# Limiting how many indirect feature-scatter DMAs the GpSimd queue has outstanding while edge features are placed into slots

A Trainium2 kernel in raw Bass, reviewed for correctness before it was run.

## The reference

~~~python
import numpy as np
import jax
import jax.numpy as jnp
def _softmax(x, axis=-1):
    return jax.nn.softmax(x, axis=axis)
def _gelu(x):
    return jax.nn.gelu(x, approximate=True)
def _silu(x):
    return jax.nn.silu(x)
def _sigmoid(x):
    return jax.nn.sigmoid(x)
def _layernorm(x, axis=-1, eps=1e-05):
    m = jnp.mean(x, axis=axis, keepdims=True)
    v = jnp.var(x, axis=axis, keepdims=True)
    return (x - m) / jnp.sqrt(v + eps)
def _scatter_add(tgt, idx, src, axis=0):
    return tgt.at[idx].add(src)
def _segment_sum(src, seg, n):
    return jax.ops.segment_sum(src, seg, n)
kernel_name = 'mk_gnn_resnorm_d4_gnn_r16_336a2b'
def setup_inputs(seed: int=0):
    np.random.seed(seed)
    _w = jnp.asarray
    def _rec_inputs():
        import jax
        import jax.numpy as jnp
        _gk = jax.random.key(seed)
        x = -0.000202 + 1 * jax.random.normal(jax.random.fold_in(_gk, 1), (6250, 64), jnp.float32)
        _s = jax.random.randint(jax.random.fold_in(_gk, 2), (100000,), 0, 6250, jnp.int32)
        _d = jax.random.randint(jax.random.fold_in(_gk, 3), (100000,), 0, 6250, jnp.int32)
        _loop = jnp.arange(6250, dtype=jnp.int32)
        src = jnp.concatenate([_s, _d, _loop])
        dst = jnp.concatenate([_d, _s, _loop])
        _o = jnp.argsort(dst, stable=True)
        src = src[_o]
        dst = dst[_o]
        edge_attr_64 = -9.77346e-05 + 0.999888 * jax.random.normal(jax.random.fold_in(_gk, 12), (206250, 64), jnp.float32)
        return (x, src, dst, edge_attr_64)
    x, src, dst, edge_attr_64 = _rec_inputs()
    def _L0_gnn_setup():
        import jax, jax.numpy as jnp
        import numpy as np
        NUM_NODES = 6250
        NUM_HYPEREDGES = 12500
        NNZ = 75000
        IN_DIM = 64
        HID_DIM = 64
        OUT_DIM = 64
        def _hypergraph_conv(x, node_idx, edge_idx, D_inv, B_inv, W, b):
            xt = x @ W
            e = B_inv[:, None] * jax.ops.segment_sum(xt[node_idx], edge_idx, num_segments=NUM_HYPEREDGES)
            out = D_inv[:, None] * jax.ops.segment_sum(e[edge_idx], node_idx, num_segments=NUM_NODES)
            return out + b
        key = jax.random.key(seed)
        k1, k2, k3, k4, k5, k6, k7, k8 = jax.random.split(key, 8)
        x = jax.random.normal(k1, (NUM_NODES, IN_DIM), dtype=jnp.float32)
        node_idx = jax.random.randint(k2, (NNZ,), 0, NUM_NODES, dtype=jnp.int64)
        edge_idx = jax.random.randint(k3, (NNZ,), 0, NUM_HYPEREDGES, dtype=jnp.int64)
        hyperedge_index = jnp.stack([node_idx, edge_idx], axis=0)
        s1 = 1.0 / np.sqrt(IN_DIM)
        s2 = 1.0 / np.sqrt(HID_DIM)
        W1 = jax.random.uniform(k4, (IN_DIM, HID_DIM), jnp.float32, -s1, s1)
        b1 = jax.random.uniform(k5, (HID_DIM,), jnp.float32, -s1, s1)
        W2 = jax.random.uniform(k6, (HID_DIM, OUT_DIM), jnp.float32, -s2, s2)
        b2 = jax.random.uniform(k7, (OUT_DIM,), jnp.float32, -s2, s2)
        return {'x': x, 'hyperedge_index': hyperedge_index, 'W1': W1, 'b1': b1, 'W2': W2, 'b2': b2}
    _L0_gnn_all = _L0_gnn_setup()
    _L0_gnn_in = {k: v for k, v in _L0_gnn_all.items() if k in ('W1', 'b1', 'W2', 'b2')}
    del _L0_gnn_all
    def _L1_gnn_setup():
        import jax, jax.numpy as jnp
        import numpy as np
        N_NODES = 3125
        N_EDGES = 50000
        D = 64
        H = 128
        key = jax.random.key(seed)
        ks = jax.random.split(key, 8)
        s = 0.05
        return {'nodes': jax.random.normal(ks[0], (N_NODES, D), jnp.float32), 'edges': jax.random.normal(ks[1], (N_EDGES, D), jnp.float32), 'We1': jax.random.normal(ks[2], (3 * D, H), jnp.float32) * s, 'be1': jnp.zeros((H,), jnp.float32), 'We2': jax.random.normal(ks[3], (H, D), jnp.float32) * s, 'be2': jnp.zeros((D,), jnp.float32), 'Wn1': jax.random.normal(ks[4], (2 * D, H), jnp.float32) * s, 'bn1': jnp.zeros((H,), jnp.float32), 'Wn2': jax.random.normal(ks[5], (H, D), jnp.float32) * s, 'bn2': jnp.zeros((D,), jnp.float32), 'senders': jax.random.randint(ks[6], (N_EDGES,), 0, N_NODES, jnp.int32), 'receivers': jax.random.randint(ks[7], (N_EDGES,), 0, N_NODES, jnp.int32)}
    _L1_gnn_all = _L1_gnn_setup()
    _L1_gnn_in = {k: v for k, v in _L1_gnn_all.items() if k in ('We1', 'be1', 'We2', 'be2', 'Wn1', 'bn1', 'Wn2', 'bn2')}
    del _L1_gnn_all
    def _L2_gnn_setup():
        import jax, jax.numpy as jnp
        import numpy as np
        N_NODES = 6250
        key = jax.random.key(seed)
        ks = jax.random.split(key, 11)
        d_in, d_out = (64, 64)
        n_edges = 100000
        x = jax.random.normal(ks[0], (N_NODES, d_in), dtype=jnp.float32)
        edge_index = jax.random.randint(ks[1], (2, n_edges), 0, N_NODES, dtype=jnp.int64)
        s = 1.0 / np.sqrt(d_in)
        return {'x': x, 'edge_index': edge_index, 'W_key': jax.random.normal(ks[2], (d_in, d_out), dtype=jnp.float32) * s, 'b_key': jax.random.normal(ks[3], (d_out,), dtype=jnp.float32) * s, 'W_query': jax.random.normal(ks[4], (d_in, d_out), dtype=jnp.float32) * s, 'b_query': jax.random.normal(ks[5], (d_out,), dtype=jnp.float32) * s, 'W_value': jax.random.normal(ks[6], (d_in, d_out), dtype=jnp.float32) * s, 'b_value': jax.random.normal(ks[7], (d_out,), dtype=jnp.float32) * s, 'W_skip': jax.random.normal(ks[8], (d_in, d_out), dtype=jnp.float32) * s, 'b_skip': jax.random.normal(ks[9], (d_out,), dtype=jnp.float32) * s}
    _L2_gnn_all = _L2_gnn_setup()
    _L2_gnn_in = {k: v for k, v in _L2_gnn_all.items() if k in ('W_key', 'b_key', 'W_query', 'b_query', 'W_value', 'b_value', 'W_skip', 'b_skip')}
    del _L2_gnn_all
    def _L3_gnn_setup():
        import jax, jax.numpy as jnp
        import numpy as np
        N_NODES = 12500
        EMBED_DIM = 64
        N_EDGES = 312500
        def _lightgcn_forward(x, edge_index):
            n = x.shape[0]
            loop = jnp.arange(n, dtype=edge_index.dtype)
            row = jnp.concatenate([edge_index[0], loop])
            col = jnp.concatenate([edge_index[1], loop])
            w = jnp.ones(row.shape[0], dtype=x.dtype)
            deg = jax.ops.segment_sum(w, row, num_segments=n)
            inv_deg = 1.0 / (deg + 1e-08)
            w = w * inv_deg[row]
            deg2 = jax.ops.segment_sum(w, row, num_segments=n)
            inv_sqrt = jnp.where(deg2 > 0, jax.lax.rsqrt(deg2 + 1e-08), 0.0)
            w = inv_sqrt[row] * w * inv_sqrt[col]
            h = jax.ops.segment_sum(w[:, None] * x[col], row, num_segments=n)
            return h
        key = jax.random.key(seed)
        k1, k2 = jax.random.split(key)
        x = jax.random.normal(k1, (N_NODES, EMBED_DIM), dtype=jnp.float32)
        edge_index = jax.random.randint(k2, (2, N_EDGES), 0, N_NODES, dtype=jnp.int64)
        return {'x': x, 'edge_index': edge_index}
    _L3_gnn_all = _L3_gnn_setup()
    _L3_gnn_in = {k: v for k, v in _L3_gnn_all.items() if k in ()}
    del _L3_gnn_all
    return {'x': x, 'src': src, 'dst': dst, 'edge_attr_64': edge_attr_64, 'L0_gnn_W1': _L0_gnn_in['W1'], 'L0_gnn_b1': _L0_gnn_in['b1'], 'L0_gnn_W2': _L0_gnn_in['W2'], 'L0_gnn_b2': _L0_gnn_in['b2'], 'L1_gnn_We1': _L1_gnn_in['We1'], 'L1_gnn_be1': _L1_gnn_in['be1'], 'L1_gnn_We2': _L1_gnn_in['We2'], 'L1_gnn_be2': _L1_gnn_in['be2'], 'L1_gnn_Wn1': _L1_gnn_in['Wn1'], 'L1_gnn_bn1': _L1_gnn_in['bn1'], 'L1_gnn_Wn2': _L1_gnn_in['Wn2'], 'L1_gnn_bn2': _L1_gnn_in['bn2'], 'L2_gnn_W_key': _L2_gnn_in['W_key'], 'L2_gnn_b_key': _L2_gnn_in['b_key'], 'L2_gnn_W_query': _L2_gnn_in['W_query'], 'L2_gnn_b_query': _L2_gnn_in['b_query'], 'L2_gnn_W_value': _L2_gnn_in['W_value'], 'L2_gnn_b_value': _L2_gnn_in['b_value'], 'L2_gnn_W_skip': _L2_gnn_in['W_skip'], 'L2_gnn_b_skip': _L2_gnn_in['b_skip']}
def reference(x, src, dst, edge_attr_64, L0_gnn_W1, L0_gnn_b1, L0_gnn_W2, L0_gnn_b2, L1_gnn_We1, L1_gnn_be1, L1_gnn_We2, L1_gnn_be2, L1_gnn_Wn1, L1_gnn_bn1, L1_gnn_Wn2, L1_gnn_bn2, L2_gnn_W_key, L2_gnn_b_key, L2_gnn_W_query, L2_gnn_b_query, L2_gnn_W_value, L2_gnn_b_value, L2_gnn_W_skip, L2_gnn_b_skip):
    import jax
    import jax.numpy as jnp
    def _L0_gnn_ref(x, hyperedge_index, W1, b1, W2, b2):
        import jax, jax.numpy as jnp
        import numpy as np
        NUM_NODES = 6250
        NUM_HYPEREDGES = 12500
        NNZ = 75000
        IN_DIM = 64
        HID_DIM = 64
        OUT_DIM = 64
        def _hypergraph_conv(x, node_idx, edge_idx, D_inv, B_inv, W, b):
            xt = x @ W
            e = B_inv[:, None] * jax.ops.segment_sum(xt[node_idx], edge_idx, num_segments=NUM_HYPEREDGES)
            out = D_inv[:, None] * jax.ops.segment_sum(e[edge_idx], node_idx, num_segments=NUM_NODES)
            return out + b
        node_idx = hyperedge_index[0]
        edge_idx = hyperedge_index[1]
        ones = jnp.ones((node_idx.shape[0],), dtype=x.dtype)
        D = jax.ops.segment_sum(ones, node_idx, num_segments=NUM_NODES)
        B = jax.ops.segment_sum(ones, edge_idx, num_segments=NUM_HYPEREDGES)
        D_inv = jnp.where(D > 0, 1.0 / D, 0.0)
        B_inv = jnp.where(B > 0, 1.0 / B, 0.0)
        h = jax.nn.relu(_hypergraph_conv(x, node_idx, edge_idx, D_inv, B_inv, W1, b1))
        y = _hypergraph_conv(h, node_idx, edge_idx, D_inv, B_inv, W2, b2)
        return y
    def _L1_gnn_ref(nodes, edges, We1, be1, We2, be2, Wn1, bn1, Wn2, bn2, senders, receivers):
        import jax, jax.numpy as jnp
        import numpy as np
        N_NODES = 3125
        N_EDGES = 50000
        D = 64
        H = 128
        edge_in = jnp.concatenate([edges, nodes[receivers], nodes[senders]], axis=-1)
        h = jax.nn.relu(edge_in @ We1 + be1)
        new_edges = h @ We2 + be2
        agg = jax.ops.segment_sum(new_edges, receivers, num_segments=nodes.shape[0])
        node_in = jnp.concatenate([agg, nodes], axis=-1)
        h2 = jax.nn.relu(node_in @ Wn1 + bn1)
        new_nodes = h2 @ Wn2 + bn2
        return new_nodes
    def _L2_gnn_ref(x, edge_index, W_key, b_key, W_query, b_query, W_value, b_value, W_skip, b_skip):
        import jax, jax.numpy as jnp
        import numpy as np
        N_NODES = 6250
        k = x @ W_key + b_key
        q = x @ W_query + b_query
        v = x @ W_value + b_value
        src = edge_index[0]
        dst = edge_index[1]
        gate = jax.nn.sigmoid(k[dst] + q[src])
        msg = gate * v[src]
        agg = jax.ops.segment_sum(msg, dst, num_segments=N_NODES)
        return agg + x @ W_skip + b_skip
    def _L3_gnn_ref(x, edge_index):
        import jax, jax.numpy as jnp
        import numpy as np
        N_NODES = 12500
        EMBED_DIM = 64
        N_EDGES = 312500
        def _lightgcn_forward(x, edge_index):
            n = x.shape[0]
            loop = jnp.arange(n, dtype=edge_index.dtype)
            row = jnp.concatenate([edge_index[0], loop])
            col = jnp.concatenate([edge_index[1], loop])
            w = jnp.ones(row.shape[0], dtype=x.dtype)
            deg = jax.ops.segment_sum(w, row, num_segments=n)
            inv_deg = 1.0 / (deg + 1e-08)
            w = w * inv_deg[row]
            deg2 = jax.ops.segment_sum(w, row, num_segments=n)
            inv_sqrt = jnp.where(deg2 > 0, jax.lax.rsqrt(deg2 + 1e-08), 0.0)
            w = inv_sqrt[row] * w * inv_sqrt[col]
            h = jax.ops.segment_sum(w[:, None] * x[col], row, num_segments=n)
            return h
        return _lightgcn_forward(x, edge_index)
    edge_index = jnp.stack([src, dst])
    x = _layernorm(x + _L0_gnn_ref(x, edge_index, L0_gnn_W1, L0_gnn_b1, L0_gnn_W2, L0_gnn_b2), axis=-1)
    x = _layernorm(x + _L1_gnn_ref(x, edge_attr_64, L1_gnn_We1, L1_gnn_be1, L1_gnn_We2, L1_gnn_be2, L1_gnn_Wn1, L1_gnn_bn1, L1_gnn_Wn2, L1_gnn_bn2, src, dst), axis=-1)
    x = _layernorm(x + _L2_gnn_ref(x, edge_index, L2_gnn_W_key, L2_gnn_b_key, L2_gnn_W_query, L2_gnn_b_query, L2_gnn_W_value, L2_gnn_b_value, L2_gnn_W_skip, L2_gnn_b_skip), axis=-1)
    x = _layernorm(x + _L3_gnn_ref(x, edge_index), axis=-1)
    return x
_drawn_inputs = setup_inputs
def setup_inputs(seed=0):
    import zlib
    import numpy as np
    out = dict(_drawn_inputs(seed))
    spreads = {'L1_gnn_be1': (0.0, 0.1),
     'L1_gnn_be2': (0.0, 0.1),
     'L1_gnn_bn1': (0.0, 0.304),
     'L1_gnn_bn2': (0.0, 0.1)}
    factors = {'edge_attr_64': 2.799, 'L0_gnn_W1': 47.009, 'L0_gnn_b1': 2.72, 'L2_gnn_b_skip': 4.83}
    for name, (base, spread) in spreads.items():
        noise = np.random.default_rng([zlib.crc32(name.encode()), seed]).standard_normal(out[name].shape)
        drawn = base * np.exp(spread * noise) if base else spread * noise
        out[name] = jnp.asarray(drawn.astype(out[name].dtype))
    for name, factor in factors.items():
        out[name] = (out[name] * factor).astype(out[name].dtype)
    return out
~~~

## The kernel before

This version passed the check below.

Parts that the change does not touch are left out, as marked.

~~~python
import concourse.bass as bass
from concourse import mybir
from contextlib import ExitStack
N = 6250
E = 206250
D = 64
H = 128
P = 128
NB = -(-N // P)
NP = NB * P
FULL = N // NB
REST = N - FULL * NB
GROUP = 7
STEPS = NB // GROUP
EP = 125
ET = E // EP
WT = 36
WE = WT * P
STRIDE = 10
SAMPLES = ET // STRIDE
EVEN = P - 16
SLOTS = P
FROWS = NB * NB * SLOTS
FCH = 4
FT = WT // FCH
CH = 7
NC = NB // CH
HALVES = ((0, 4), (4, 7))
RING = 7
UNITS_P = 2 * NB
BANK_BLOCKS = ((0, 1), (2, 3), (4, 5), (6,))
NB4 = -(-NB // 4) * 4
RB = 3
RCH = RB * WT
CHUNKS_R = -(-NB // RB)
EPS = 1e-5
DEG_EPS = 1e-8
def build(nc, x, src, dst, feat, W1, b1, W2, b2, We1, be1, We2, be2, Wn1, bn1, Wn2, bn2,
# ... lines 39 to 43 left out
    ARENA = 147 * 1024
    ALU = mybir.AluOpType
    ACT = mybir.ActivationFunctionType
    AX = mybir.AxisListType
    ctx = ExitStack()
    with ctx:
        def sb(name, shape, dt=f32):
            return ctx.enter_context(nc.sbuf_tensor(name, shape, dt))
        def sem(name):
            return ctx.enter_context(nc.semaphore(name))
        W_TAB = [D + 1, D + 1, D, D, H, D, D]
        tab = [nc.dram_tensor(f"tab{k}", (NP, w), f32, kind="Internal").ap()
               for k, w in enumerate([D + 1, D + 1, D, D, H, D, D])]
        tab_src = {4: nc.dram_tensor("tab_l1_src", (NP, H), f32, kind="Internal").ap(),
                   5: nc.dram_tensor("tab_l2_src", (NP, H), f32, kind="Internal").ap()}
        acc = [nc.dram_tensor(f"acc{k}", (NP + P, w), f32, kind="Internal").ap() for k, w in enumerate(W_TAB)]
        cnt_t = nc.dram_tensor("cnt_t", (NC, P, NB * CH * P), bf16, kind="Internal").ap()
        cnt_s = nc.dram_tensor("cnt_s", (NB, P, NB * P), bf16, kind="Internal").ap()
        deg_rows = nc.dram_tensor("deg_rows", (NP, 1), f32, kind="Internal").ap()
        feat_slot = nc.dram_tensor("feat_slot", (FROWS, D), f32, kind="Internal").ap()
        slot_rows = nc.dram_tensor("slot_rows", (NB, 2 * NB, P), bf16, kind="Internal").ap()
        arena = sb("arena", [P, ARENA // 4])
        taken = {}
        def carve(kb, n, dt=f32, parts=P):
            a = int(kb * 256)
            size = {f32: 4, i32: 4, bf16: 2}[dt] * n
            b = a + -(-size // 4)
# ... lines 71 to 73 left out
        XA = sb("XA", [P, NB, D + 2])
        XR = XA[:, :, 0:D]
        AG = carve(26, NB * H)
        NW = carve(51, NB * H).rearrange("p (b f) -> p b f", b=NB)
        NV = carve(76, NB * H).rearrange("p (b f) -> p b f", b=NB)
        TB = carve(101, NB * (D + 1))
        SK = sb("SK", [P, NB, D])
        st = sb("st", [P, 8, NB])
        SUM, VAR, BDEG, DDEG, BINV, DINV, SCL, TMP = range(8)
# ... lines 83 to 100 left out
        XT = carve(114, NB * P)
        AT = carve(76, NB * P)
# ... lines 103 to 137 left out
        SD = sb("SD", [P, NB * 2 * NB], bf16)
# ... lines 139 to 142 left out
        spare_room = SK[:, :, :].rearrange("p b f -> p (b f)")
        fwin = [spare_room[:, i * FT * D:(i + 1) * FT * D] for i in range(2)]
        sidx_w = spare_room[:, 2 * FT * D:2 * FT * D + NB * WT].bitcast(i32)
        srcw = carve(26, NB * WT, i32)
        dstw = carve(33, NB * WT, i32)
# ... lines 148 to 177 left out
        ND = carve(68, CH * (D + 1))
# ... lines 179 to 197 left out
        PAIRS = (0, 2, 4, 5)
# ... lines 199 to 201 left out
        PS = ctx.enter_context(nc.psum_tensor("PS", [P, 8 * 512], f32))
# ... lines 203 to 258 left out
        fwin_in = [sem(f"fwin_in{i}") for i in range(2)]
        feat_put = [sem(f"feat_put{i}") for i in range(2)]
        placed_ready = sem("placed_ready")
        total_made = sem("total_made")
# ... lines 263 to 328 left out
        WEIGHTS = 16 * 25
        LIN = ["l0a", "l0b", "l1pq", "l1h", "l2"]
        UNITS = {"l0a": 7, "l0b": 7, "l1pq": 13, "l1h": 7, "l2": 13}
# ... lines 332 to 338 left out
        CHUNKS = -(-NB // 4)
        def chunk_nodes(c):
            return slice(c * 4 * P, min(NB, c * 4 + 4) * P)
        PRODUCTS = [1, 2, 3, 6]
        SOURCES = [1, 3, 6]
        TAB_STORES = [16, 32, 48, 64, 32, 64, 80]
        ON_V = (2, 5)
        ON_A = tuple(c for c in range(NC) if c not in ON_V)
        SLOT_PASSES = [4, 5]
        FAST = list(range(7))
        GB = NB * NC
        GENERAL = [k for k in range(7) if k not in FAST] or list(range(7))
        OWN_STEPS = [4, 4, 4, 4, 7, 5, 4]
        TILES = {k: ET * sum(j < k for j in GENERAL) for k in range(7)}
        DONE = {k: sum(j < k for j in GENERAL) + 1 for k in range(7)}
        VSTEPS = {k: ET * sum(OWN_STEPS[j] for j in GENERAL if j < k) for k in range(7)}
        BY_DST = [True, False, True, False, True, True, False]
        nodes = lambda ap: ap.rearrange("(p b) f -> p (b f)", p=P)
        def later(w, c, n):
            return not isinstance(w, int) or w * NC + c >= n
        def load_windows(eng, of, to):
            eng.wait_ge(start_ready, 1)
# ... lines 361 to 381 left out
        def _(sp):
# ... lines 383 to 416 left out
            for i in range(NC):
                z = feat_slot[i * (FROWS // NC):(i + 1) * (FROWS // NC), :].rearrange("(p r) f -> p r f", p=P)
                sp.dma_start(z, zero[:, 0:D].rearrange("p (a f) -> p a f", a=1).to_broadcast((P, FROWS // NC // P, D)))\
                    .then_inc(filled[int(i > 0)], 16)
            sp.wait_ge(rows_kept, NB)
            sp.dma_start(slot_rows.rearrange("w k s -> k w s"), rowsT.rearrange("k (w s) -> k w s", w=NB))\
# ... lines 423 to 462 left out
            def slots(k):
# ... lines 464 to 470 left out
                def load(w):
                    if k == 4:
                        for h in range(2):
                            sp.wait_ge(feat_put[h], w * (FCH // 2 * FT * 16) + FCH // 2 * FT * 16)
                    for c in range(NC):
                        if not isinstance(w, int):
                            sp.wait_ge(pre_made, w * NC + (m * GB + c + 1 - NC))
                        for kk, to in ((0, selS[c]), (1, selT[c])):
# ... lines 479 to 506 left out
                        sp.dma_start(ft[:, :], ftv[:, bass.ts(t, 1), :].rearrange("p a f -> p (a f)")).then_inc(ft_in, 16)
                sp.wait_ge(added[k], 16 * ET)
                sp.dma_start(AG[:, 0:NB * w], nodes(acc[k][0:NP, :])).then_inc(agg_in_general, 16)
            with sp.If(fast):
                layer0()
            with sp.If(1 - fast):
                for k in range(4):
                    sp.wait_ge(tab_ready, k + 1)
                    if k < 2:
                        sp.dma_start(nodes(tab[k]), TB).then_inc(tab_stored_g, 16)
                    else:
                        sp.dma_start(tab[k].rearrange("(p b) f -> p b f", p=P), NW[:, :, 0:D]).then_inc(tab_stored_g, 16)
                    general(k)
            for k in range(4, 7):
                w = W_TAB[k]
                sp.wait_ge(tab_ready, k + 1)
                if k == 4:
                    sp.dma_start(nodes(tab[4]), NW[:, :, :].rearrange("p b f -> p (b f)")).then_inc(tab_stored, 16)
                    sp.dma_start(nodes(tab_src[4]), NV[:, :, :].rearrange("p b f -> p (b f)")).then_inc(tab_stored, 16)
                elif k == 5:
                    sp.dma_start(tab[5].rearrange("(p b) f -> p b f", p=P), NW[:, :, 0:D]).then_inc(tab_stored, 16)
                    sp.dma_start(nodes(tab_src[5]), NV[:, :, :].rearrange("p b f -> p (b f)")).then_inc(tab_stored, 16)
                else:
                    sp.dma_start(tab[k].rearrange("(p b) f -> p b f", p=P), NW[:, :, 0:D]).then_inc(tab_stored, 16)
                if k in FAST:
                    with sp.If(fast):
                        (slots if k in SLOT_PASSES else product)(k)
                    with sp.If(1 - fast):
                        general(k)
                else:
                    general(k)
            sp.wait_ge(out_ready, 1)
            sp.dma_start(out[0:EVEN * NB, :].rearrange("(p b) f -> p b f", p=EVEN), SK[0:EVEN, :, :]).then_inc(out_stored, 16)
            sp.dma_start(out[EVEN * NB:FULL * NB, :].rearrange("(p b) f -> p b f", p=FULL - EVEN),
                         SK[EVEN:FULL, :, :]).then_inc(out_stored, 16)
            sp.dma_start(out[FULL * NB:N, :].rearrange("(p b) f -> p b f", p=1),
                         SK[FULL:FULL + 1, 0:REST, :]).then_inc(out_stored, 16)
            sp.wait_ge(out_stored, 48)
        @block.gpsimd
        def _(pool):
            pool.memset(wn1x[:, :], 0.0).then_inc(weights_clear, 1)
            pool.wait_ge(weights_clear, 1)
            pool.memset(wpq[D:D + 1, H:2 * H], 0.0).then_inc(weights_clear, 1)
            pool.wait_ge(weights_clear, 2)
            pool.memset(be2c[:, :], 0.0).then_inc(weights_clear, 1)
            pool.memset(zero[:, :], 0.0).then_inc(pool_const, 1)
            pool.memset(SK[:, :, :], 0.0).then_inc(pool_const, 1)
            pool.memset(ident[:, :], 0.0).then_inc(pool_const, 1)
            pool.memset(lower[:, :], 0.0).then_inc(pool_const, 1)
            pool.memset(ones_row[:, :], 1.0).then_inc(pool_const, 1)
            pool.memset(epsc[:, 0:1], EPS).then_inc(pool_const, 1)
            pool.memset(epsc[:, 1:2], DEG_EPS).then_inc(pool_const, 1)
            pool.wait_ge(pool_const, 4)
            pool.affine_select(out=ident[:, :], in_=ident[:, :], compare_op=ALU.not_equal, fill=1.0,
                               base=0, pattern=[[-1, P]], channel_multiplier=1).then_inc(pool_const, 1)
            pool.affine_select(out=lower[:, :], in_=lower[:, :], compare_op=ALU.is_ge, fill=1.0,
                               base=0, pattern=[[1, P]], channel_multiplier=-1).then_inc(pool_const, 1)
            pool.iota(rowid[:, :], pattern=[[0, 1]], base=NP, channel_multiplier=1,
                      allow_small_or_imprecise_dtypes=True).then_inc(pool_const, 1)
            def general(k):
                w = W_TAB[k]
                pool.wait_ge(tab_stored_g if k < 4 else tab_stored, TAB_STORES[k])
                idx = lambda c: bass.IndirectOffsetOnAxis(ap=gcol[:, c:c + 1].bitcast(u32), axis=0)
                pool.wait_ge(zeroed, 16 * k + 16)
                pool.memset(mark[:, k:k + 1], 0.0).then_inc(tile_done, 1)
                with pool.Fori(0, ET) as t:
                    pool.wait_ge(cols, t + (TILES[k] + 1))
                    pool.nop(nofuse=True)
                    if k in (4, 5):
                        pool.indirect_dma_start(msg[:, 0:w], None, tab[k], idx(0)).then_inc(gathered[k], 16)
                        pool.indirect_dma_start(msg2[:, 0:H], None, tab_src[k], idx(1)).then_inc(gathered[k], 16)
                    else:
                        pool.indirect_dma_start(msg[:, 0:w], None, tab[k], idx(1 if BY_DST[k] else 0))\
                            .then_inc(gathered[k], 16)
                    pool.wait_ge(tot_ready, t + (TILES[k] + 1))
                    pool.nop(nofuse=True)
                    pool.indirect_dma_start(acc[k], bass.IndirectOffsetOnAxis(ap=sidx[:, 0:1].bitcast(u32), axis=0),
                                            tot[:, 0:w], None, compute_op=ALU.add).then_inc(added[k], 16)
                    pool.wait_ge(added[k], 16 * t + 16)
                    pool.nop(nofuse=True)
                    pool.memset(mark[:, k:k + 1], 0.0).then_inc(tile_done, 1)
            def last_parts():
                n = CH * W_TAB[5]
                def body(w, odd, first=False):
                    for c in range(NC):
                        i = (c + odd) % 2
                        pool.wait_ge(msg_mid, w * NC + (GB + c + 1))
                        pool.tensor_tensor(parts3[i][:, 2 * n:3 * n], hid[i][:, 0:n], parts3[i][:, n:2 * n], ALU.subtract)\
                            .then_inc(msg_lo, 1)
                blocks(pool, body)
            pool.memset(identb[:, :], 0.0).then_inc(const_ready, 1)
            pool.memset(upperb[:, :], 0.0).then_inc(const_ready, 1)
            pool.memset(ones_col[:, :], 1.0).then_inc(const_ready, 1)
            pool.memset(sd1[:, :], 0.0).then_inc(const_ready, 1)
            pool.iota(iota1[:, :], pattern=[[1, P]], base=1, channel_multiplier=0,
                      allow_small_or_imprecise_dtypes=True).then_inc(const_ready, 1)
            for to, step_, base in ((wcol, 1, 0), (wfirst, P, 0), (wrow, NP, -NB)):
                pool.iota(to[:, :], pattern=[[step_, NB]], base=base, channel_multiplier=0,
                          allow_small_or_imprecise_dtypes=True).then_inc(const_ready, 1)
            pool.iota(spare[:, :], pattern=[[0, 1]], base=FROWS, channel_multiplier=1,
                      allow_small_or_imprecise_dtypes=True).then_inc(const_ready, 1)
            pool.iota(pnum1[:, :], pattern=[[0, 1]], base=1, channel_multiplier=1,
                      allow_small_or_imprecise_dtypes=True).then_inc(const_ready, 1)
            pool.memset(ones_colb[:, :], 1.0).then_inc(const_ready, 1)
            pool.memset(prefix[:, :], 1.0).then_inc(const_ready, 1)
            pool.wait_ge(const_ready, 12)
            pool.affine_select(out=identb[:, :], in_=identb[:, :], compare_op=ALU.not_equal, fill=1.0,
                               base=0, pattern=[[-1, P]], channel_multiplier=1).then_inc(const_ready, 1)
            pool.affine_select(out=upperb[:, :], in_=upperb[:, :], compare_op=ALU.is_ge, fill=1.0,
                               base=-1, pattern=[[-1, P]], channel_multiplier=1).then_inc(const_ready, 1)
            prefix3 = prefix.rearrange("p (b t) -> p b t", b=RB)
            pool.affine_select(out=prefix3, in_=prefix3, compare_op=ALU.is_ge, fill=0.0,
                               base=0, pattern=[[-WT, RB], [0, WT]], channel_multiplier=1).then_inc(const_ready, 1)
            pool.wait_ge(const_ready, 15)
            pool.affine_select(out=prefix3, in_=prefix3, compare_op=ALU.is_ge, fill=0.0,
                               base=-1, pattern=[[WT, RB], [1, WT]], channel_multiplier=-1).then_inc(const_ready, 1)
            pool.wait_ge(start_ready, 1)
            pool.iota(classes.rearrange("p (b t) -> p b t", b=NB), pattern=[[1, NB], [0, WT]], base=0, channel_multiplier=0,
                      allow_small_or_imprecise_dtypes=True).then_inc(const_ready, 1)
            pool.wait_ge(filled[0], 16)
            pool.wait_ge(x_split, 1)
            def fetch(w, c):
                h = c % 2
                first = pool.value_load(start_i[0:1, bass.ds(w, 1)], min_val=0, max_val=E - WE)
                if not isinstance(w, int) or w > 0 or c >= 2:
                    pool.wait_ge(feat_put[h], w * (FCH // 2 * FT * 16) + c // 2 * FT * 16)
                pool.dma_start(fwin[h].rearrange("p (t f) -> p t f", t=FT),
                               feat[bass.ds(first, WE), :].rearrange("(p t) f -> p t f", p=P)[:, c * FT:(c + 1) * FT, :])\
                    .then_inc(fwin_in[h], 16)
            def fetch_rows(w, odd):
                pool.wait_ge(srow_made, w + 1)
                if not isinstance(w, int) or w >= 2:
                    for h in range(2):
                        pool.wait_ge(feat_put[h], w * (FCH // 2 * FT * 16) - FCH // 2 * FT * 16)
                pool.dma_start(sidx_p[odd][:, :], sidx_w[:, bass.ds(w * WT, WT)]).then_inc(sidx_kept, 16)
            def put_features(w, odd, more=True):
                for c in range(FCH):
                    h = c % 2
                    if c == 0:
                        pool.wait_ge(sidx_kept, w * 16 + 16)
                    pool.wait_ge(fwin_in[h], w * (FCH // 2 * 16) + (c // 2 * 16 + 16))
                    pool.nop(nofuse=True)
                    for t in range(FT):
                        n = c * FT + t
                        pool.indirect_dma_start(
                            feat_slot, bass.IndirectOffsetOnAxis(ap=sidx_p[odd][:, n:n + 1].bitcast(u32), axis=0),
                            fwin[h][:, t * D:(t + 1) * D], None, bounds_check=FROWS - 1, oob_is_err=False)\
                            .then_inc(feat_put[h], 16)
                        if t == 2 and c < FCH - 1:
                            fetch(w, c + 1)
                        if t == 2 and c == FCH - 1 and more:
                            fetch(w + 1, 0)
                        if t == 5 and c == FCH - 1 and more:
                            fetch_rows(w + 1, 1 - odd)
            fetch(0, 0)
            fetch_rows(0, 0)
            put_features(0, 0)
            put_features(1, 1)
            with pool.Fori(1, 3) as i:
                put_features(i * 2, 0)
                put_features(i * 2 + 1, 1)
            pool.wait_ge(filled[1], 16 * (NC - 1))
            with pool.Fori(3, NB // 2) as i:
                put_features(i * 2, 0)
                put_features(i * 2 + 1, 1)
            put_features(NB - 1, 0, False)
            pool.wait_ge(flag_ready, 1)
            fast = pool.value_load(flag_i[0:1, 0:1], min_val=0, max_val=1)
            for k in range(7):
                if k == 5:
                    with pool.If(fast):
                        last_parts()
                with pool.If(1 - fast):
                    general(k)
        @block.tensor
        def _(pe):
            pe.wait_ge(pool_const, 10)
            pe.wait_ge(const_ready, 16)
            def fold_weights():
                nc.tensor.transpose(PS[0:D, 0:H], we2[:, :], ident[:, :]).then_inc(fold_made, 1)
                pe.wait_ge(fold_kept, 1)
                nc.tensor.matmul(PS[:, 512:512 + H], we2T[:, :], wn1a[:, :], start=True, stop=True)
                nc.tensor.matmul(PS[0:D + 2, 1024:1024 + H], be2c[:, :], wn1a[:, :], start=True, stop=True).then_inc(fold_made, 1)
            def turn(name, i, src, wi):
                if i >= 2:
                    pe.wait_ge(xT_copied, turns_before[name] + i - 1)
                for j in range(GROUP):
                    at = i % 2 * 1024 + j * P
                    last = nc.tensor.transpose(PS[0:wi, at:at + P], src[:, i * GROUP + j, 0:wi], ident[:, :])
                last.then_inc(xT_made, 1)
            def linear(name, src, weight, wo, two=False):
                pe.wait_ge(lin_in, LIN.index(name) + 1)
                turn(name, 0, src, D + 1)
                for i in range(STEPS):
                    if i + 1 < STEPS:
                        turn(name, i + 1, src, D + 1)
                    pe.wait_ge(xT_copied, turns_before[name] + i + 1)
                    for u in units_of_step(name, i):
                        if u >= 2:
                            pe.wait_ge(lin_kept, units_before[name] + u - 1)
                            if two:
                                pe.wait_ge(lin_kept_q, (UNITS["l1pq"] if name == "l2" else 0) + u - 1)
                        for h in range(1 + two):
                            for j, b in enumerate(unit_blocks(name, u)):
                                at = 2048 + u % 2 * 1024 + h * 512 + j * wo
                                last = nc.tensor.matmul(PS[:, at:at + wo], XT[0:D + 1, b * P:(b + 1) * P],
                                                        weight[:, h * wo:(h + 1) * wo], start=True, stop=True)
                            last.then_inc(lin_made_q if h else lin_made, 1)
            def node_mlp():
                name = "l1h"
                AG3 = AG.rearrange("p (b f) -> p b f", b=NB)
                pe.wait_ge(lin_in, LIN.index(name) + 1)
                for i in range(STEPS):
                    turn(name, i, XA, D + 2)
                def turn_sums(i):
                    if i < 2:
                        pe.wait_ge(xT_copied, turns_before[name] + STEPS - 1 + i)
                    else:
                        pe.wait_ge(aT_copied, i - 1)
                    for j in range(GROUP):
                        at = (i + 1) % 2 * 1024 + j * P
                        last = nc.tensor.transpose(PS[:, at:at + P], AG3[:, i * GROUP + j, :], ident[:, :])
                    last.then_inc(aT_made, 1)
                def hidden(c):
                    at = 2048 + c % 2 * 512
                    cols_ = chunk_nodes(c)
                    n = cols_.stop - cols_.start
                    if c >= 2:
                        pe.wait_ge(hid_kept, c - 1)
                    nc.tensor.matmul(PS[:, at:at + n], wn1x[:, :], XT[0:D + 2, cols_], start=True, stop=False)
                    pe.wait_ge(aT_copied, (cols_.stop // P - 1) // GROUP + 1)
                    nc.tensor.matmul(PS[:, at:at + n], wfold[:, :], AT[:, cols_], start=False, stop=True).then_inc(hid_made, 1)
                def outputs(u):
                    blocks_ = unit_blocks(name, u)
                    pe.wait_ge(hid_kept, blocks_[-1] // 4 + 1)
                    if u >= 2:
                        pe.wait_ge(lin_kept, units_before[name] + u - 1)
                    for j, b in enumerate(blocks_):
                        at = 3072 + u % 2 * 512 + j * D
                        last = nc.tensor.matmul(PS[:, at:at + D], h2T[:, b * P:(b + 1) * P], wn2[:, :], start=True, stop=True)
                    last.then_inc(lin_made, 1)
                turn_sums(0)
                sums_turned, put = 1, 0
                for c in range(CHUNKS):
                    while sums_turned < min(STEPS, (4 * c + 7) // GROUP + 1):
                        turn_sums(sums_turned)
                        sums_turned += 1
                    hidden(c)
                    while sums_turned == STEPS and put < STEPS and unit_blocks(name, put)[-1] // 4 < c:
                        outputs(put)
                        put += 1
                while put < STEPS:
                    outputs(put)
                    put += 1
            def edge_pass(k):
                w = W_TAB[k]
                with pe.Fori(0, ET) as t:
                    pe.wait_ge(cols, t + (TILES[k] + 1))
                    nc.tensor.matmul(PS[0:EP, 0:EP], scol[:, 0:1].to_broadcast((EP, EP)), ident[0:EP, 0:EP],
                                     start=True, stop=True).then_inc(sT_made, 1)
                    if k == 4:
                        pe.wait_ge(ft_in, 16 * t + 16)
                        nc.tensor.matmul(PS[0:D, 1024:1024 + EP], ft[:, :], ident[0:EP, 0:EP], start=True, stop=True)\
                            .then_inc(ftT_made, 1)
                        pe.wait_ge(ftT_kept, t + 1)
                        nc.tensor.matmul(PS[0:EP, 1536:1536 + H], ftT[:, :], we1[:, 0, :], start=True, stop=True)\
                            .then_inc(fe_made, 1)
                    pe.wait_ge(eq_made, t + (TILES[k] + 1))
                    nc.tensor.matmul(PS[0:EP, 512:512 + w], eq[:, :], msg[:, 0:w], start=True, stop=True)\
                        .then_inc(tot_made, 1)
            def place_edges():
                def count_before(w, odd):
                    o = ohx[odd]
                    pe.wait_ge(oh_made, w + 1)
                    if later(w, 0, 1):
                        pe.wait_ge(before_kept, w)
                    for i in range(4):
                        n = 4 * RCH if i < 3 else NB * WT - 12 * RCH
                        nc.tensor.matmul(PS[:, i * 512:i * 512 + n], upperb[:, :], o[:, i * 4 * RCH:i * 4 * RCH + n],
                                         start=True, stop=False, skip_group_check=True)
# ... lines 787 to 821 left out
                def body(w, odd, last=None):
                    if last is None or last < NB:
                        count_before(w, odd)
                    if not isinstance(w, int) or w >= 3:
                        rows_of(w - 3)
                    if last is None or last < NB:
                        add_tiles_before(w, odd)
                    if not isinstance(w, int) or 1 <= w <= NB:
                        ranks_of(w - 1)
                    if not isinstance(w, int) or 2 <= w <= NB + 1:
                        fill_slots(w - 2, odd)
                for w in range(3):
# ... lines 834 to 841 left out
            def make_counts():
                def counts(w, c, first):
                    pe.wait_ge(hot_made, w * NC + (c + 1))
                    for q, one, two, made in ((2 * c, oht_c[c], ohs_c[c], ct_made), (2 * c + 1, ohs_c[c], oht_c[c], cs_made)):
                        if q == 0 and not first:
                            pe.wait_ge(ct_kept, w * NC)
                        elif q in (1, 2) and not first:
                            wait_cs(pe, w - 1, NC - q)
                        elif q >= 3 and q % 2:
# ... lines 851 to 868 left out
                def body(w, odd, first=False):
                    for c in range(NC):
                        counts(w, c, first)
                        if c >= 2:
                            add_rows(w, c - 2, odd)
                        elif not first:
                            add_rows(w - 1, NC + c - 2, 1 - odd)
                blocks(pe, body)
                for c in range(NC - 2, NC):
                    add_rows(NB - 1, c, 0)
            def turn_chunk(c):
                if not isinstance(c, int) or c > 0:
                    pe.wait_ge(xT_copied, c)
                pe.wait_ge(nd_made, c + 1)
# ... lines 883 to 886 left out
            def hidden_chunk(c):
                if not isinstance(c, int) or c > 0:
                    pe.wait_ge(lin_kept, c)
                pe.wait_ge(xT_copied, c + 1)
# ... lines 891 to 894 left out
            def by_source(k):
                n, m, w3 = PRODUCTS.index(k), SOURCES.index(k), 3 * W_TAB[k]
                table = (0, 2, 3)[m]
                def chunk(o, first=False):
                    for i in range(CH):
                        if first:
                            pe.wait_ge(split_made, table * NC + i + 1)
                        for h, (lo, hi) in enumerate(HALVES):
                            u = 2 * i + h
                            pe.wait_ge(ring_in[u % RING], o * 32 + 16 * (n * 2 * CH + u // RING + 1))
                            for bank, js in enumerate(BANK_BLOCKS):
                                if u == 0 and (m > 0 or not first):
                                    pe.wait_ge(bank_kept, o * 4 + (4 * NC * m - 3 + bank))
                                for j in js:
# ... lines 909 to 918 left out
                            last.then_inc(ring_used, 1)
                        if k == 1 and not first:
                            if i == 2:
                                turn_chunk(o - 1)
# ... lines 923 to 927 left out
            def by_target():
                n, w3 = 1, 3 * D
                def group(g, first=False):
                    for i in range(CH):
                        if not first:
                            pe.wait_ge(y_kept, g * CH + (NB + i + 1 - CH))
                        elif i == 4:
# ... lines 935 to 959 left out
            def slots(k):
# ... lines 961 to 973 left out
                def meet(w, c, odd):
# ... lines 975 to 981 left out
                    for j in range(CH):
# ... lines 983 to 985 left out
                        for s in range(3):
                            last = nc.tensor.matmul(PS[:, to:to + P], selS[c][:, cut],
                                                    qsplit[:, (b * 3 + s) * H:(b * 3 + s + 1) * H],
                                                    start=s == 0 and (k != 4 or j < 2), stop=False, skip_group_check=True)
                        for s in range(3):
                            last = nc.tensor.matmul(PS[:, to:to + w_], selT[c][:, cut],
# ... lines 992 to 1000 left out
                def add_up(w, c, odd):
                    half = int(c >= 4)
                    if c in (0, 4) and (m > 0 or later(w, 0, 1)):
                        pe.wait_ge(zb_kept if half else za_kept, w + m * NB)
                    pe.wait_ge(msg_lo, w * NC + (m * GB + c + 1))
# ... lines 1006 to 1011 left out
                def body(w, odd, first=False):
                    for c in range(NC):
                        transpose_features(w, c, odd)
                        for lag, part in ((2, meet), (4, add_up)):
                            if c >= lag:
                                part(w, c - lag, odd)
                            elif not first:
                                part(w - 1, NC + c - lag, 1 - odd)
                blocks(pe, body)
# ... lines 1021 to 1055 left out
        def _(act):
# ... lines 1057 to 1091 left out
            def place_edges():
# ... lines 1093 to 1134 left out
                def body(w, odd, last=None):
                    if last is None or last < NB:
                        keep_totals(w, odd)
                        repeat_pay(w, odd)
                    if not isinstance(w, int) or w >= 3:
                        keep_rows(w - 3)
                    if last is None or last < NB:
                        keep_before(w)
                    if not isinstance(w, int) or 1 <= w <= NB:
                        keep_rank(w - 1, 1 - odd)
                    if not isinstance(w, int) or 2 <= w <= NB + 1:
                        keep_slots(w - 2)
                for w in range(3):
# ... lines 1148 to 1153 left out
            def make_counts():
# ... lines 1155 to 1160 left out
                def body(w, odd, n, last=False):
                    reused = not isinstance(n, int) or n > 0
                    for c in range(NC):
                        if c == 2 and not last:
                            repeat_slots(w + 1, 1 - odd)
                        if c == 0 and reused:
# ... lines 1167 to 1219 left out
            def slots(k):
# ... lines 1221 to 1259 left out
                def first_part(w):
                    if m > 0 or later(w, 0, 1):
                        act.wait_ge(zb_kept, w + m * NB)
                    act.wait_ge(agg_made, w * NC + (m * GB + 4))
                    nc.scalar.activation(y0[:, 0:3 * w_], PS[:, 3072:3072 + 3 * w_], ACT.Copy).then_inc(za_kept, 1)
                def body(w, odd, first=False):
                    for c in range(NC):
                        keep_features(w, c, odd)
                        if c >= 2:
                            messages(w, c - 2, odd)
                        elif not first:
                            messages(w - 1, NC + c - 2, 1 - odd)
                    first_part(w)
# ... lines 1273 to 1307 left out
        def _(dve):
# ... lines 1309 to 1313 left out
            V = nc.vector
# ... lines 1315 to 1428 left out
            def place_edges():
                dve.wait_ge(const_ready, 17)
                dve.wait_ge(window_in, 32 * NB)
                TS, STT, TT = V.tensor_scalar, V.scalar_tensor_tensor, V.tensor_tensor
# ... lines 1433 to 1524 left out
            def make_counts():
                def one_hots(w, c, odd, first):
                    if not first:
                        dve.wait_ge(cs_made, w * NC + (c + 1 - NC))
                    if c == 0:
# ... lines 1530 to 1537 left out
                def keep(w, c, odd, n):
                    if c not in ON_V:
                        return
                    if not isinstance(n, int) or n > 0:
                        dve.wait_ge(cnt_stored[odd], n * 32)
                        dve.wait_ge(y_made, w - 1)
# ... lines 1544 to 1550 left out
                def body(w, odd, n, first=False):
                    for c in range(NC):
                        one_hots(w, c, odd, first)
                        if c > 0:
                            keep(w, c - 1, odd, n)
                        if c == 3 and not first:
                            add_parts(w - 1, 1 - odd)
                dve.wait_ge(rows_stored, 16)
# ... lines 1559 to 1674 left out
            def slots(k):
# ... lines 1676 to 1692 left out
                def select_sums(w, c):
                    if later(w, 0, 1):
                        dve.wait_ge(agg_made, w * NC + (m * GB + c + 1 - NC))
                    if c == 0:
                        if m > 0 or later(w, 0, 1):
                            dve.wait_ge(sel_made, w * NC + m * GB)
                        V.tensor_copy(sum4.rearrange("p (b a) -> p b a", a=4),
# ... lines 1700 to 1739 left out
                def body(w, odd, first=False):
                    for c in range(NC):
# ... lines 1742 to 1748 left out
                        if old:
                            last_part(*old)
                        if c == 4 and not first:
                            second_part(w - 1)
                blocks(dve, body)
# ... lines 1754 to 1759 left out
            def fast_or_general(k):
# ... lines 1761 to 1765 left out
                with dve.If(1 - fast):
                    edge_pass(k)
                    dve.wait_ge(agg_in_general, 16 * k + 16)
                    if k not in SLOT_PASSES:
                        gstep(V.tensor_copy(ysum3[:, :, 0:D], sums(D)))
            TB3 = TB.rearrange("p (b f) -> p b f", b=NB)
# ... lines 1772 to 1827 left out
_INS = ['x', 'src', 'dst', 'edge_attr_64', 'L0_gnn_W1', 'L0_gnn_b1', 'L0_gnn_W2', 'L0_gnn_b2',
# ... lines 1829 to 1831 left out
_OUTS = [((N, D), 'float32')]
def kernel(**inputs):
# ... lines 1834 to 1839 left out
    for name in _INS:
        a = _np.ascontiguousarray(inputs[name])
        arrays[f"in_{name}_dram"] = a
        args.append(nc.dram_tensor(f"in_{name}_dram", a.shape, _mybir.dt.from_np(a.dtype), kind="ExternalInput").ap())
    for i, (shape, dtype) in enumerate(_OUTS):
        dt = _mybir.dt.from_np(_np.dtype(dtype))
        args.append(nc.dram_tensor(f"out_{i}_dram", shape, dt, kind="ExternalOutput").ap())
# ... lines 1847 to 1850 left out
~~~

## The change

The slot-placement phase scatters 36 columns of edge features per window into `feat_slot`, one indirect DMA per column, all issued from GpSimd. The change adds `two_in_flight`, which runs before each scatter and waits on the existing `feat_put` semaphores so that no more than two scatters are outstanding at a time. For the first two columns of a chunk, the wait is expressed against the previous chunk, or the last chunk of the previous window. No new semaphore or buffer is needed.

~~~diff
--- before.py
+++ after.py
@@ -638,8 +638,14 @@
                 if not isinstance(w, int) or w >= 2:
                     for h in range(2):
                         pool.wait_ge(feat_put[h], w * (FCH // 2 * FT * 16) - FCH // 2 * FT * 16)
                 pool.dma_start(sidx_p[odd][:, :], sidx_w[:, bass.ds(w * WT, WT)]).then_inc(sidx_kept, 16)
+            def two_in_flight(w, c, t):
+                if t < 2:
+                    w, c, t = (w, c - 1, t + FT) if c > 0 else (w - 1, FCH - 1, t + FT)
+                if not isinstance(w, int) or w >= 0:
+                    pool.wait_ge(feat_put[c % 2], w * (FCH // 2 * FT * 16) + (c // 2 * FT + t - 1) * 16)
+                    pool.nop(nofuse=True)
             def put_features(w, odd, more=True):
                 for c in range(FCH):
                     h = c % 2
                     if c == 0:
@@ -647,8 +653,9 @@
                     pool.wait_ge(fwin_in[h], w * (FCH // 2 * 16) + (c // 2 * 16 + 16))
                     pool.nop(nofuse=True)
                     for t in range(FT):
                         n = c * FT + t
+                        two_in_flight(w, c, t)
                         pool.indirect_dma_start(
                             feat_slot, bass.IndirectOffsetOnAxis(ap=sidx_p[odd][:, n:n + 1].bitcast(u32), axis=0),
                             fwin[h][:, t * D:(t + 1) * D], None, bounds_check=FROWS - 1, oob_is_err=False)\
                             .then_inc(feat_put[h], 16)
~~~

## The check

The check is the build for the chip, then a run in the instruction-level simulator with its race detector on. The run must end, and the outputs must be finite and agree with the reference within bounds. The ways it can end:

A. it passes
B. a data race: two accesses to the same memory (SBUF, PSUM or DRAM) that nothing orders, a PSUM bank conflict among them
C. a semaphore race: a wait that different increments can meet, or an increment or clear that is not ordered with a wait and can change what the wait sees
D. deadlock or hang: instructions wait on each other for ever, whether the build finds the cycle, the simulator stops, or the run times out
E. NaN or inf turns up in an output or on the way
F. wrong values: finite, but they differ from the reference by more than the check allows
G. a read of memory that was never written or still holds another tile's data, or an access out of bounds
H. the build refuses the kernel: no space, an operand or instruction that the hardware rules do not allow, or a check of the builder such as low-precision accumulation
I. the chip stops the program with an error

## The review, before the run

**Counts.** `FCH` is 4 and `FT` is 9, so each `feat_put[h]` gains 2·9·16 = 288 per window.
- For `t >= 2` the target is `w*288 + (c//2*9 + t-1)*16`. At that point `w*18 + c//2*9 + t` scatters have been issued on that semaphore, so one may remain.
- For `t = 0` the target moves to chunk `c-1` with `t+FT = 9`: 8 of its 9 scatters.
- For `t = 1` it is 9 of 9.
- For `c = 0` it becomes `(w-1)*288 + (17+t)*16`, which is 17 or 18 of 18.
- For `w = 0, c = 0, t < 2` the window becomes -1 and the wait is skipped.

No target exceeds what has been issued, so no wait starves.

**Deadlock.** Every new wait is on scatters the same engine has already issued. Their inputs were already waited for through `fwin_in` and `sidx_kept`. No new dependency on another engine arises.

**Loop variables.** In the `Fori` bodies `w` is an expression. `w - 1` and products with constants are already used elsewhere, as in `add_rows(w - 1, ...)`. The two loops and the peeled windows 0, 1 and 48 cover all 49 windows.

**Buffers.** The reuse guards of `fwin` and `sidx_p` are unchanged. The data written and the indices are the same. More waiting cannot introduce a memory race, an uninitialised read or a different value.

**Semaphore identity.** This is the place that deserves the least trust. Before the change, Pool's waits on `feat_put` either covered every scatter issued on that semaphore or were already known to be met, and SP's wait was unambiguous too:
- `fetch` waits for `w*288 + c//2*144`, the whole earlier use of that half. The next scatters on that half come only after this wait and the fetched data.
- The wait in `fetch_rows` is implied by earlier `fetch` waits.
- SP's wait for `w*288 + 288` is unambiguous, because the next window's scatters on each half are held behind `fetch`.

The new waits are partial. Take `w=0, c=0, t=2`. Scatters 0 and 1 have both been issued with `.then_inc(feat_put[h], 16)`, and nothing orders their completions. The wait asks for `feat_put[0] >= 16`.

Scatter 0 can meet it, scatter 1 can meet it, or a mixture of their per-engine increments can. At `t=3` the target is 32 with three scatters issued, and the same holds on to `t=8`. At the next chunk's `t=0`, the target is 8 of 9 with two outstanding. Only the `t=1` waits are exact.

The Trainium skill's page on DMA bandwidth and descriptors describes this case. A DMA's 16 increments come from engines that finish independently, so two DMAs in flight on one semaphore let a later one fill the count meant for an earlier one. It advises one semaphore per in-flight slot.

Sharing the GpSimd queue does not help, since the page gives no completion order across the 16 engines. `pool.nop(nofuse=True)` only holds the issuing sequencer.

The intermediate waits guard no data, so the result would be right in any order. A detector that judges the wait itself would still object. The rest of the kernel avoids this shape: `ring_in[u % RING]`, `filled[int(i > 0)]` and `cnt_stored[odd]` separate outstanding transfers. The partial wait `pool.wait_ge(pool_const, 4)` counts compute instructions of one engine, not DMAs.

The remaining doubt is whether the detector treats DMAs on one GpSimd queue as completing in order. If it does, this passes. Alternating two semaphores by column parity, with each wait covering all increments issued on its semaphore, would remove the ambiguity.

**Build.** The extra register-valued waits, up to 72 per loop body, add instructions. Other loops already carry many of the same form.

Chances: A 36%, B 3%, C 54%, D 3%, E 0%, F 1%, G 0%, H 3%, I 0%.

Forecast: C

## The result

The version failed with a semaphore race.

~~~text
SemaphoreRace: Pool (I-2056) waits for semaphore $159 feat_put0 >= 16, which can be met by Pool (I-2051) (incremented it to 16) and also by Pool (I-2054) (incremented it to 32): on hardware the wait may pass after either.
~~~

## The repair

A later version passed the same check. Against the failing version:

~~~diff
--- before.py
+++ after.py
@@ -622,49 +622,40 @@
                                base=-1, pattern=[[WT, RB], [1, WT]], channel_multiplier=-1).then_inc(const_ready, 1)
             pool.wait_ge(start_ready, 1)
             pool.iota(classes.rearrange("p (b t) -> p b t", b=NB), pattern=[[1, NB], [0, WT]], base=0, channel_multiplier=0,
                       allow_small_or_imprecise_dtypes=True).then_inc(const_ready, 1)
             pool.wait_ge(filled[0], 16)
             pool.wait_ge(x_split, 1)
             def fetch(w, c):
                 h = c % 2
                 first = pool.value_load(start_i[0:1, bass.ds(w, 1)], min_val=0, max_val=E - WE)
-                if not isinstance(w, int) or w > 0 or c >= 2:
-                    pool.wait_ge(feat_put[h], w * (FCH // 2 * FT * 16) + c // 2 * FT * 16)
                 pool.dma_start(fwin[h].rearrange("p (t f) -> p t f", t=FT),
                                feat[bass.ds(first, WE), :].rearrange("(p t) f -> p t f", p=P)[:, c * FT:(c + 1) * FT, :])\
                     .then_inc(fwin_in[h], 16)
             def fetch_rows(w, odd):
                 pool.wait_ge(srow_made, w + 1)
-                if not isinstance(w, int) or w >= 2:
-                    for h in range(2):
-                        pool.wait_ge(feat_put[h], w * (FCH // 2 * FT * 16) - FCH // 2 * FT * 16)
                 pool.dma_start(sidx_p[odd][:, :], sidx_w[:, bass.ds(w * WT, WT)]).then_inc(sidx_kept, 16)
-            def two_in_flight(w, c, t):
-                if t < 2:
-                    w, c, t = (w, c - 1, t + FT) if c > 0 else (w - 1, FCH - 1, t + FT)
-                if not isinstance(w, int) or w >= 0:
-                    pool.wait_ge(feat_put[c % 2], w * (FCH // 2 * FT * 16) + (c // 2 * FT + t - 1) * 16)
-                    pool.nop(nofuse=True)
             def put_features(w, odd, more=True):
                 for c in range(FCH):
                     h = c % 2
                     if c == 0:
                         pool.wait_ge(sidx_kept, w * 16 + 16)
                     pool.wait_ge(fwin_in[h], w * (FCH // 2 * 16) + (c // 2 * 16 + 16))
                     pool.nop(nofuse=True)
                     for t in range(FT):
                         n = c * FT + t
-                        two_in_flight(w, c, t)
+                        if n >= 2 or not isinstance(w, int) or w > 0:
+                            pool.wait_ge(feat_put[n % 2], w * (WT // 2 * 16) + n // 2 * 16)
+                            pool.nop(nofuse=True)
                         pool.indirect_dma_start(
                             feat_slot, bass.IndirectOffsetOnAxis(ap=sidx_p[odd][:, n:n + 1].bitcast(u32), axis=0),
                             fwin[h][:, t * D:(t + 1) * D], None, bounds_check=FROWS - 1, oob_is_err=False)\
-                            .then_inc(feat_put[h], 16)
+                            .then_inc(feat_put[n % 2], 16)
                         if t == 2 and c < FCH - 1:
                             fetch(w, c + 1)
                         if t == 2 and c == FCH - 1 and more:
                             fetch(w + 1, 0)
                         if t == 5 and c == FCH - 1 and more:
                             fetch_rows(w + 1, 1 - odd)
             fetch(0, 0)
             fetch_rows(0, 0)
             put_features(0, 0)
~~~

## Which parts matter

Each of these was run through the same check:

- only the part of the repair at lines 631 to 632 (from `if not isinstance(w, int) or w > 0 or c >= 2:`) of the failing version: failed with a semaphore race, as before
- only the part of the repair at lines 657 to 657 (from `two_in_flight(w, c, t)`) of the failing version: failed with a semaphore race, as before
- only the part of the repair at lines 661 to 661 (from `.then_inc(feat_put[h], 16)`) of the failing version: deadlocked ("DeadlockException: Deadlock detected! / simulate(): machine quiescent with 35 timeline(s) still parked — deadlock: /   core 0 I-1410: parked on SemWait { wait: SyncWait { sync_type: semaphore, id: 159, ant_name: Some("feat_put0"), wait_mode: sem_ge_imm, wait_value: Some(288), wait_reg: None }, receive_overhead_ns: 0 }")
- the repair without its part at lines 631 to 632 (from `if not isinstance(w, int) or w > 0 or c >= 2:`) of the failing version: deadlocked ("DeadlockException: Deadlock detected! / simulate(): machine quiescent with 35 timeline(s) still parked — deadlock: /   core 0 I-1410: parked on SemWait { wait: SyncWait { sync_type: semaphore, id: 159, ant_name: Some("feat_put0"), wait_mode: sem_ge_imm, wait_value: Some(288), wait_reg: None }, receive_overhead_ns: 0 }")
- the repair without its part at lines 638 to 647 (from `if not isinstance(w, int) or w >= 2:`) of the failing version: passed the check
- the repair without its part at lines 661 to 661 (from `.then_inc(feat_put[h], 16)`) of the failing version: failed with a semaphore race, as before

## Why

**The fault.** Two lines cause it together. `two_in_flight` waits with `pool.wait_ge(feat_put[c % 2], w * (FCH // 2 * FT * 16) + (c // 2 * FT + t - 1) * 16)`. Every scatter of a chunk increments that same semaphore with `.then_inc(feat_put[h], 16)`, where `h = c % 2`. Before column `t`, for `t >= 2`, `t` scatters of the chunk have been issued on the semaphore, and the wait asks for `t - 1` of them. The remaining one is still in flight, and nothing says which one it is.

**The message.** The target 16 on `feat_put0` arises only once among these waits: at `w=0, c=0, t=2`, since `(0 + 2 - 1) * 16 = 16`. The waits of `fetch` have targets that are multiples of 144.

The order on the Pool queue is scatter 0, scatter 1, then this wait, then scatter 2. The wait is therefore I-2056. The increments to 16 and to 32 are those of scatter 0 and scatter 1, I-2051 and I-2054. Neither scatter is ordered after the other, so the wait may pass after either. The program stops at the first ambiguous wait. By the same arithmetic later waits are ambiguous too, except the `t=1` ones, which ask for all nine scatters of the previous chunk.

**What removes it.** The repair moves the increment to `feat_put[n % 2]` and waits before scatter `n` for `w * (WT // 2 * 16) + n // 2 * 16` on that semaphore. Exactly `w*18 + n//2` scatters have been issued there, so the wait needs all of them. The one scatter still allowed in flight, `n - 1`, counts on the other semaphore. This is a cure: the wait now proves that scatter `n - 2` has finished.

**Which parts are needed.**
- The new wait alone (line 657) still races. At `n=2` it asks for 16 on `feat_put0` while both scatters still increment it. The repair without line 661 fails the same way.
- The new increment alone (line 661) deadlocks. By the old formula, at `t=4` Pool waits for 48, while only `n=0` and `n=2` have been issued on `feat_put0`, giving 32.
- Keeping the wait in `fetch` (lines 631 to 632) deadlocks. `fetch(0, 2)` follows scatter 11 and waits for 144 on `feat_put0`. Scatters 0, 2, …, 10 give 96. The scatters that would supply the rest, 12, 14 and 16, stand later on the same Pool queue.
- Removing that wait from the failing version alone leaves the race.

The `fetch` wait is also no longer needed. When `fetch(w, c + 1)` is issued, scatter `9c + 2` has been issued, and the waits before it and its predecessor prove every scatter up to `9c` complete. The previous reader of that `fwin` half ended at `9c - 1`.

**What has nothing to do with it.** The part at lines 638 to 647 removes the waits in `fetch_rows` and the helper, which nothing calls once line 657 is replaced. The repair without this part passes.

SP's wait for `w*288 + 288` also survives unchanged, because each parity still gains 18 · 16 = 288 per window.

**Not settled.** Both deadlock reports print one of 35 parked timelines, waiting for 288 on `feat_put0`, without its engine. The target fits SP's first wait, which would be a consequence. Keeping the old wait call with the new increments and without the `fetch` wait was not run; by arithmetic it would still stop at `t=4`.

## On a chip

The ambiguity is real on a chip: the Trainium skill's page on DMA bandwidth and descriptors says that two DMAs in flight on one semaphore can fill each other's counts. By the code the harm here would be only a looser limit on outstanding scatters, since these partial waits guard no data and the exact waits in `fetch` protect `fwin`. No run on a chip is shown.

## The review in hindsight

The review was right, and it named the very wait that failed: "Take `w=0, c=0, t=2`", with `feat_put[0] >= 16` and two scatters issued. The deciding step was to compare each wait's target with the number of scatters already issued on that semaphore, and not merely to check that the target could be reached. That separated "no wait starves" from the question whether only one set of increments can meet the wait. Its open doubt, whether the detector takes DMAs on one GpSimd queue as completing in order, is answered by the message: it does not.

The proposed remedy, two semaphores by column parity, is the one the repair uses. It left one thing unsaid: when the existing `feat_put` pair is reused, the wait in `fetch`, whose target `w*288 + c//2*144` assumes a count per chunk half, must go or be recomputed. Counting the even columns issued by `fetch(0, 2)` gives 96 against 144, and the run that kept that wait deadlocked.

## What to carry to other kernels

When a change throttles DMAs by waiting for "all but the last" on a semaphore, check whether the one left out increments the same semaphore. If it does, and nothing else orders it after the others, the wait is ambiguous even on a single queue; give each in-flight slot its own semaphore and make every wait cover all that was issued on it, except what something else orders after the counted ones. When increments move to another semaphore, recompute every other wait on it, because a target that counted the old grouping can become unreachable and deadlock the queue.
